# A change to a kernel

A Trainium2 kernel in Tile for eight cores. Each change is traced through the code before it is run; then its result is given, and at the end why.

## The inputs

From the reference program:

~~~python
kernel_name = 'mk_adaln_d1_jaxref_r8_7fcaa9'
~~~

The reference program's inputs, by name, type and shape, before any split over the cores:

~~~text
L0_attn_x: bfloat16 [8, 256, 256]
L0_attn_W_qkv: bfloat16 [8192, 256]
L0_attn_W_z: bfloat16 [4096, 256]
L0_attn_W_b: bfloat16 [32, 256]
L0_attn_W_a: bfloat16 [32, 256]
L0_attn_conv_w: bfloat16 [8192, 4]
L0_attn_dt_bias: bfloat16 [32]
L0_attn_A_log: bfloat16 [32]
L0_attn_norm_w: bfloat16 [128]
L0_attn_W_out: bfloat16 [256, 4096]
L0_ffn_w_gate: bfloat16 [256, 1024]
L0_ffn_w_up: bfloat16 [256, 1024]
L0_ffn_w_down: bfloat16 [1024, 256]
L0_c: bfloat16 [8, 256]
L0_wmod: bfloat16 [256, 1536]
~~~

## The kernel

This version passes the check below.

~~~python
import math
import concourse.bass as bass
from concourse import mybir
BF = mybir.dt.bfloat16
F32 = mybir.dt.float32
OP = mybir.AluOpType
AF = mybir.ActivationFunctionType
AX = mybir.AxisListType
GROUPS = [list(range(8))]
MESH = ("core_a", "core_b", "hbm")
B, T, C = 8, 256, 256
LN_SHIFT = 40.0
def input_shard_spec():
    return {
        "L0_attn_W_z": (MESH, None),
        "L0_attn_W_b": (MESH, None),
        "L0_attn_W_a": (MESH, None),
        "L0_attn_dt_bias": (MESH,),
        "L0_attn_A_log": (MESH,),
        "L0_attn_W_out": (None, MESH),
    }
def kernel(tc, ins, outs):
    nc = tc.nc
    out = outs[0]
    V, S, G, PE, SP = nc.vector, nc.scalar, nc.gpsimd, nc.tensor, nc.sync
    pid = nc.sync.partition_id()
    x_in = ins["L0_attn_x"]
    wqkv_in = ins["L0_attn_W_qkv"]
    conv_in = ins["L0_attn_conv_w"]
    with (
        tc.tile_pool(name="const", bufs=1) as cp,
        tc.tile_pool(name="work", bufs=2) as wk,
        tc.tile_pool(name="inv", bufs=2) as w1,
        tc.tile_pool(name="keep", bufs=8) as kp,
        tc.tile_pool(name="ps", bufs=1, space=bass.MemoryType.PSUM) as pp,
        tc.tile_pool(name="dram", bufs=1, space=bass.MemoryType.DRAM) as dp,
    ):
        raw_cm = tc.tile_pool(name="raw", bufs=1)
        rw = raw_cm.__enter__()
        turn = {}
        def bank(q):
            turn[q] = turn.get(q, -1) + 1
            return q[turn[q] % len(q)]
        def ps(name, q="abcdefgh"):
            q = bank(q)
            return pp.tile([128, 512], F32, name=name, tag="ps" + q)
        def order(later, earlier):
            tc.add_manual_dep(later.ins, earlier.ins.name,
                              mybir.DependencyInfo(mybir.DependencyClass.NoSync, mybir.DependencyReason.DATA),
                              reason="table order")
        def psb(name, q="abcdefgh"):
            q = bank(q)
            return pp.tile([128, 1024], BF, name=name, tag="ps" + q)
        x_sb = rw.tile([128, 16, C], BF, name="x_sb")
        c8 = rw.tile([8, C], BF, name="c8")
        S.preload_act_table_set("natural_log_exp_and_others")
        SP.dma_start(out=c8[:], in_=ins["L0_c"][:])
        for b0, b1 in ((0, 1), (1, 3), (3, 5), (5, 8)):
            SP.dma_start(out=x_sb[:, 2 * b0:2 * b1, :], in_=x_in[b0:b1].rearrange("b (n p) c -> p (b n) c", p=128))
        wmod = rw.tile([128, 2, 1536], BF, name="wmod")
        wmod_v = ins["L0_wmod"].rearrange("(k p) f -> p k f", p=128)
        S.dma_start(out=wmod[:, :, 0:512], in_=wmod_v[:, :, 0:512])
        SP.dma_start(out=wmod[:, :, 512:1536], in_=wmod_v[:, :, 512:1536])
        wba8 = rw.tile([8, C], BF, name="wba8")
        wraw = rw.tile([128, 8, C], BF, name="wraw")
        convw = rw.tile([128, 8, 4], BF, name="convw")
        for base, n, t0 in ((0, 256, 0), (2048, 256, 2), (4096, 512, 4)):
            SP.dma_start(out=wraw[:, t0:t0 + n // 128, :],
                         in_=wqkv_in[bass.ds(pid * n + base, n), :].rearrange("(n p) c -> p n c", p=128))
            SP.dma_start(out=convw[:, t0:t0 + n // 128, :],
                         in_=conv_in[bass.ds(pid * n + base, n), :].rearrange("(n p) c -> p n c", p=128))
        SP.dma_start(out=wba8[0:4], in_=ins["L0_attn_W_b"][:])
        SP.dma_start(out=wba8[4:8], in_=ins["L0_attn_W_a"][:])
        dtb = rw.tile([128, 4], BF, name="dtb")
        alog = rw.tile([128, 4], BF, name="alog")
        SP.dma_start(out=dtb[:], in_=ins["L0_attn_dt_bias"][:].partition_broadcast(128))
        SP.dma_start(out=alog[:], in_=ins["L0_attn_A_log"][:].partition_broadcast(128))
        wzraw = rw.tile([128, 4, C], BF, name="wzraw")
        SP.dma_start(out=wzraw[:], in_=ins["L0_attn_W_z"].rearrange("(n p) c -> p n c", p=128))
        woraw = rw.tile([128, 2, 512], BF, name="woraw")
        SP.dma_start(out=woraw[:], in_=ins["L0_attn_W_out"].rearrange("(n p) d -> p n d", p=128))
        normw = rw.tile([128, 1], BF, name="normw")
        SP.dma_start(out=normw[:], in_=ins["L0_attn_norm_w"][:].rearrange("(p o) -> p o", o=1))
        neg = rw.tile([32, 386], F32, name="neg")
        G.memset(neg[:], -1e30)
        ident = cp.tile([128, 128], BF, name="ident")
        G.memset(ident[:], 0.0)
        G.affine_select(out=ident[:], in_=ident[:], pattern=[[-1, 128]], compare_op=OP.not_equal, fill=1.0,
                        base=0, channel_multiplier=1)
        zero = cp.tile([128, 258], BF, name="zero")
        G.memset(zero[:], 0.0)
        NSYS, N, PITCH, MAT = 128, 16, 2064, 16512
        grow_d = dp.tile([32, 386], F32, name="grow_d")
        SP.dma_start(out=grow_d[:], in_=neg[:])
        sysm = [dp.tile([NSYS * PITCH], BF, name=f"sysm{i}") for i in range(4)]
        sysv = [dp.tile([NSYS * PITCH], BF, name=f"sysv{i}") for i in range(8)]
        def zero_fill(g):
            for t in sysv[2 * g:2 * g + 2]:
                SP.dma_start(out=t[:].rearrange("(p g f) -> p g f", p=128, f=258),
                             in_=zero[:].rearrange("p (o f) -> p o f", o=1).to_broadcast([128, 8, 258]))
        def blocks(t):
            return t[:].rearrange("(s x) -> s x", x=PITCH)[:, 0:N * 128].rearrange("s (a w) -> s a w", w=128)[:, :, 0:N]
        def mats(t, b):
            return t[:].rearrange("(m y) -> m y", y=MAT)[(b % 2) * 8:(b % 2) * 8 + 8, 0:16384].rearrange("m (r w) -> r m w", w=128)
        ptc = psb("ptc")
        for k in range(2):
            PE.transpose(ptc[:, k * 8:k * 8 + 8], c8[:, k * 128:(k + 1) * 128], ident[0:8, 0:8])
        wbaT = rw.tile([128, 2, 8], BF, name="wbaT")
        sc = rw.tile([128, 2, 8], F32, name="sc")
        c_f = rw.tile([128, 2, 8], F32, name="c_f")
        c_e = rw.tile([128, 2, 8], F32, name="c_e")
        sc3 = cp.tile([128, 2, 8, 3], BF, name="sc3")
        res = rw.tile([128, 2, 8], F32, name="res")
        S.copy(c_f[:].rearrange("p k b -> p (k b)"), ptc[:, 0:16])
        S.activation(c_e[:], c_f[:], AF.Abs)
        S.activation(c_e[:], c_e[:], AF.Exp, scale=-1.0)
        S.activation(c_e[:], c_e[:], AF.Ln, bias=1.0)
        V.tensor_scalar(sc[:], c_f[:], 0.0, None, OP.min)
        V.tensor_tensor(sc[:], sc[:], c_e[:], OP.subtract)
        sc_exp = S.activation(sc[:], sc[:], AF.Exp)
        V.tensor_tensor(sc[:], sc[:], c_f[:], OP.mult)
        V.tensor_copy(sc3[:, :, :, 0], sc[:])
        V.tensor_tensor(res[:], sc[:], sc3[:, :, :, 0], OP.subtract)
        V.tensor_copy(sc3[:, :, :, 1], res[:])
        V.tensor_tensor(res[:], res[:], sc3[:, :, :, 1], OP.subtract)
        sc3_last = V.tensor_copy(sc3[:, :, :, 2], res[:])
        half_shift = cp.tile([128, 2], F32, name="half_shift")
        G.memset(half_shift[:, 0:1], -0.5 * LN_SHIFT * math.log(2.0))
        G.memset(half_shift[:, 1:2], 0.5 * LN_SHIFT * math.log(2.0))
        mhalf = cp.tile([128, 1], F32, name="mhalf")
        G.memset(mhalf[:], -0.5)
        ones_bf = cp.tile([128, 1], BF, name="ones_bf")
        G.memset(ones_bf[:], 1.0)
        ones_f = rw.tile([128, 128], F32, name="ones_f")
        G.memset(ones_f[:], 1.0)
        utri = rw.tile([128, 128], F32, name="utri")
        G.affine_select(out=utri[:], in_=ones_f[:], pattern=[[1, 128]], compare_op=OP.is_ge, fill=0.0,
                        base=0, channel_multiplier=-1)
        onehot = cp.tile([8, 2, 128], F32, name="onehot")
        G.memset(onehot[:], 1.0)
        for p in range(2):
            G.affine_select(out=onehot[:, p, :], in_=onehot[:, p, :], pattern=[[1, 128]], compare_op=OP.is_ge,
                            fill=0.0, base=128 * p, channel_multiplier=-32)
            G.affine_select(out=onehot[:, p, :], in_=onehot[:, p, :], pattern=[[-1, 128]], compare_op=OP.is_ge,
                            fill=0.0, base=31 - 128 * p, channel_multiplier=32)
        modT = cp.tile([128, 12, 8], F32, name="modT")
        pm_last = [None]
        def modulation(a0, a1, one):
            pm = ps("pm")
            for blk in range(a0, a1):
                for k in range(2):
                    pm_last[0] = PE.matmul(pm[:, blk * 24:blk * 24 + 24], wmod[:, k, blk * 128:(blk + 1) * 128],
                              sc3[:, k, :, :].rearrange("p b j -> p (b j)"), start=(k == 0), stop=(k == 1))
            V.tensor_reduce(modT[:, a0:a1].rearrange("p a b -> p (a b)"),
                            pm[:, a0 * 24:a1 * 24].rearrange("p (a j) -> p a j", j=3), axis=AX.X, op=OP.add)
            V.tensor_scalar(modT[:, one:one + 2, :], modT[:, one:one + 2, :], 1.0, None, OP.add)
        modulation(0, 4, 2)
        def clamp_gate(ap, shape, pool):
            sg = pool.tile(shape, F32, name=f"sg{shape[0]}", bufs=1)
            V.tensor_scalar(sg[:], ap, 0.0, 2.0, OP.is_ge, OP.mult)
            V.scalar_tensor_tensor(ap, ap, -1.0, ap, OP.mult, OP.max)
            V.tensor_scalar(ap, ap, 0.25, None, OP.max)
            V.scalar_tensor_tensor(ap, sg[:], -1.0, ap, OP.add, OP.mult)
        hT = cp.tile([128, 2, B * T], BF, name="hT")
        mv = rw.tile([128, 16, 2], F32, name="mv")
        rstd = rw.tile([128, 16], F32, name="rstd")
        lnexp = []
        for b in range(B):
            for i in (2 * b, 2 * b + 1):
                st = rw.tile([128, 6], F32, name="st", bufs=8)
                order(V.bn_stats(st[:], x_sb[:, i, :]), sc3_last)
                V.bn_aggr(mv[:, i, :], st[:])
            V.tensor_scalar(rstd[:, 2 * b:2 * b + 2], mv[:, 2 * b:2 * b + 2, 1], 1e-5, None, OP.add)
            order(S.activation(rstd[:, 2 * b:2 * b + 2], rstd[:, 2 * b:2 * b + 2], AF.Ln), sc_exp)
            lnexp.append(S.activation(rstd[:, 2 * b:2 * b + 2], rstd[:, 2 * b:2 * b + 2], AF.Exp, scale=-0.5))
            xn = rw.tile([128, 2, C], BF, name="xn", bufs=8)
            pt = psb("pth")
            for i in range(2):
                V.tensor_scalar(xn[:, i, :], x_sb[:, 2 * b + i, :], mv[:, 2 * b + i, 0:1], rstd[:, 2 * b + i:2 * b + i + 1],
                                OP.subtract, OP.mult)
                for k in range(2):
                    PE.transpose(pt[:, k * 256 + i * 128:k * 256 + (i + 1) * 128], xn[:, i, k * 128:(k + 1) * 128], ident[:])
            S.activation(hT[:, 0, b * T:(b + 1) * T], pt[:, 0:256], AF.Identity,
                         scale=modT[:, 2, b:b + 1], bias=modT[:, 0, b:b + 1])
            S.activation(hT[:, 1, b * T:(b + 1) * T], pt[:, 256:512], AF.Identity,
                         scale=modT[:, 3, b:b + 1], bias=modT[:, 1, b:b + 1])
        wT = cp.tile([128, 2, 1024], BF, name="wT")
        for k in range(2):
            pt = psb("ptw")
            for n in range(8):
                order(PE.transpose(pt[:, n * 128:(n + 1) * 128], wraw[:, n, k * 128:(k + 1) * 128], ident[:]), pm_last[0])
            S.copy(wT[:, k, :], pt[:])
        wzT = cp.tile([128, 2, 512], BF, name="wzT")
        pt = psb("ptz")
        for k in range(2):
            for n in range(4):
                PE.transpose(pt[:, k * 512 + n * 128:k * 512 + (n + 1) * 128], wzraw[:, n, k * 128:(k + 1) * 128], ident[:])
        S.copy(wzT[:].rearrange("p k f -> p (k f)"), pt[:])
        wo = cp.tile([128, 4, C], BF, name="wo")
        pt = psb("pto")
        for h in range(4):
            for n in range(2):
                PE.transpose(pt[:, h * 256 + n * 128:h * 256 + (n + 1) * 128], woraw[:, n, h * 128:(h + 1) * 128], ident[:])
        nwf = cp.tile([128, 1], F32, name="nwf")
        V.tensor_copy(nwf[:], normw[:])
        V.tensor_scalar(wo[:].rearrange("p h c -> p (h c)"), pt[:], nwf[:], None, OP.mult)
        diag = cp.tile([128, 8, 4, 128], BF, name="diag")
        for n in range(8):
            G.affine_select(out=diag[:, n], in_=convw[:, n, :].rearrange("p (j o) -> p j o", o=1).to_broadcast([128, 4, 128]),
                            pattern=[[0, 4], [-1, 128]], compare_op=OP.is_equal, fill=0.0, base=0, channel_multiplier=1)
        ptb = psb("ptb")
        for k in range(2):
            PE.transpose(ptb[:, k * 8:k * 8 + 8], wba8[:, k * 128:(k + 1) * 128], ident[0:8, 0:8])
        V.tensor_copy(wbaT[:].rearrange("p k b -> p (k b)"), ptb[:, 0:16])
        modulation(4, 12, 8)
        clamp_gate(modT[:, 4:6, :], [128, 2, 8], rw)
        bias8 = rw.tile([128, 8], F32, name="bias8")
        G.memset(bias8[:], 0.0)
        V.tensor_copy(bias8[:, 4:8], dtb[:])
        colt = cp.tile([128, 16, 4], F32, name="colt")
        pba = ps("pba")
        for i in range(16):
            for k in range(2):
                PE.matmul(pba[:, i * 8:(i + 1) * 8], hT[:, k, i * 128:(i + 1) * 128], wbaT[:, k, :], start=(k == 0), stop=(k == 1))
        ba = rw.tile([128, 16, 8], F32, name="ba")
        V.tensor_tensor(ba[:], pba[:, 0:128].rearrange("p (i h) -> p i h", h=8),
                        bias8[:].rearrange("p (o h) -> p o h", o=1).to_broadcast([128, 16, 8]), OP.add)
        ab = rw.tile([128, 16, 8], F32, name="ab")
        S.activation(ab[:], ba[:], AF.Abs)
        S.activation(ab[:], ab[:], AF.Exp, scale=-1.0)
        S.activation(ab[:], ab[:], AF.Ln, bias=1.0)
        ea = rw.tile([128, 4], F32, name="ea")
        act_ea = S.activation(ea[:], alog[:], AF.Exp)
        for s_ in lnexp:
            order(act_ea, s_)
        lnb = rw.tile([128, 16, 4], F32, name="lnb")
        V.scalar_tensor_tensor(lnb[:], ba[:, :, 0:4], 0.0, ab[:, :, 0:4], OP.min, OP.subtract)
        spl = rw.tile([128, 16, 4], F32, name="spl")
        V.scalar_tensor_tensor(spl[:], ba[:, :, 4:8], 0.0, ab[:, :, 4:8], OP.max, OP.add)
        ld = rw.tile([128, 16, 4], F32, name="ld")
        V.scalar_tensor_tensor(ld[:], spl[:], -1.0, ea[:].rearrange("p (o h) -> p o h", o=1).to_broadcast([128, 16, 4]),
                               OP.mult, OP.mult)
        ldp = rw.tile([128, 8, 2, 4], F32, name="ldp")
        G.memset(ldp[:], 0.0)
        ldv = ld[:].rearrange("p (b i) h -> p b i h", i=2)
        V.tensor_copy(ldp[:, :, 1, :], ldv[:, :, 0, :])
        ld2 = ld[:].rearrange("p i h -> p (i h)")
        ldp2 = ldp[:].rearrange("p b i h -> p (b i h)")
        pgc = ps("pgc")
        PE.matmul(pgc[:, 0:64], utri[:], ld2, start=True, stop=False)
        PE.matmul(pgc[:, 0:64], ones_f[:], ldp2, start=False, stop=True)
        V.tensor_tensor(colt[:], lnb[:], pgc[:, 0:64].rearrange("p (i h) -> p i h", h=4), OP.subtract)
        pgr = ps("pgr")
        ldr = rw.tile([128, 2, 2, 8, 4], F32, name="ldr")
        G.memset(ldr[:, 1, 0], 0.0)
        G.tensor_copy(ldr[:, 0], ld[:].rearrange("p (b i) h -> p i b h", i=2))
        G.tensor_copy(ldr[:, 1, 1], ldv[:, :, 0, :])
        PE.matmul(pgr[0:64, 0:128], ldr[:, 0].rearrange("p i b h -> p (i b h)"), utri[:], start=True, stop=False)
        PE.matmul(pgr[0:64, 0:128], ldr[:, 1].rearrange("p i b h -> p (i b h)"), ones_f[:], start=False, stop=True)
        grow = rw.tile([64, 128], F32, name="grow")
        V.tensor_copy(grow[:], pgr[0:64, 0:128])
        SP.dma_start(out=grow_d[:, 1:129], in_=grow[0:32])
        SP.dma_start(out=grow_d[:, 129:257], in_=grow[32:64])
        SP.dma_start(out=grow_d[:, 258:386], in_=grow[32:64])
        raw_cm.__exit__(None, None, None)
        p1_cm = tc.tile_pool(name="p1", bufs=2, reuse_waits="tile")
        p1 = p1_cm.__enter__()
        zs = cp.tile([128, 16, 512], BF, name="zs")
        def zgate(before):
            last = None
            for i in range(16):
                pz = ps("pz", "efgh")
                for k in range(2):
                    PE.matmul(pz[:], hT[:, k, i * 128:(i + 1) * 128], wzT[:, k, :], start=(k == 0), stop=(k == 1))
                sl = S.activation(zs[:, i, :], pz[:], AF.Silu)
                for s_ in before:
                    order(sl, s_)
                silus.append(sl)
        silus = []
        tabled = []
        state = {}
        decays = {}
        def decay(b):
            e = p1.tile([128, 4, 386], F32, name="e", bufs=2)
            SP.dma_start(out=e[:].rearrange("p h t -> p (h t)"),
                         in_=grow_d[b * 4:b * 4 + 4, :].rearrange("h t -> (h t)").partition_broadcast(128))
            def colb(i):
                return colt[:, 2 * b + i, :].rearrange("p (h o) -> p h o", o=1).to_broadcast([128, 4, 128])
            G.tensor_tensor(e[:, :, 1:129], e[:, :, 1:129], colb(0), OP.add)
            G.tensor_tensor(e[:, :, 129:257], e[:, :, 129:257], colb(0), OP.add)
            G.tensor_tensor(e[:, :, 258:386], e[:, :, 258:386], colb(1), OP.add)
            for o in (1, 258):
                G.affine_select(out=e[:, :, o:o + 128], in_=e[:, :, o:o + 128], pattern=[[0, 4], [1, 128]],
                                compare_op=OP.is_ge, fill=-1e30, base=0, channel_multiplier=-1)
            d = p1.tile([128, 4, 386], BF, name="d", bufs=3)
            act_d = S.activation(d[:].rearrange("p h t -> p (h t)"), e[:].rearrange("p h t -> p (h t)"), AF.Exp)
            if silus:
                order(act_d, back)
            else:
                tabled.append(act_d)
            decays[b] = d
        def phase1(b):
            q1 = "efgh" if b < 4 and b % 2 else "abcd"
            if b not in decays:
                decay(b)
            d = decays.pop(b)
            qp = p1.tile([128, 8, 260], BF, name="qp")
            G.memset(qp[:, :, 0:4], 0.0)
            for n2 in range(4):
                pq = ps("pq", q1)
                for n in range(2):
                    for k in range(2):
                        ct = 2 * n2 + n
                        PE.matmul(pq[:, n * 256:(n + 1) * 256], wT[:, k, ct * 128:(ct + 1) * 128],
                                  hT[:, k, b * T:(b + 1) * T], start=(k == 0), stop=(k == 1))
                S.copy(qp[:, 2 * n2:2 * n2 + 2, 4:260], pq[:].rearrange("p (n t) -> p n t", n=2))
            qk = p1.tile([128, 4, 256], BF, name="qk")
            sq = p1.tile([128, 4, 256], BF, name="sq", bufs=1)
            for n2 in range(2):
                pc = ps("pc", q1)
                for n in range(2):
                    ct = 2 * n2 + n
                    for j in range(4):
                        PE.matmul(pc[:, n * 256:(n + 1) * 256], diag[:, ct, j, :], qp[:, ct, 1 + j:257 + j],
                                  start=(j == 0), stop=(j == 3))
                V.tensor_copy(qk[:, 2 * n2:2 * n2 + 2, :], pc[:].rearrange("p (n t) -> p n t", n=2))
                V.tensor_tensor(sq[:, 2 * n2:2 * n2 + 2, :], qk[:, 2 * n2:2 * n2 + 2, :], qk[:, 2 * n2:2 * n2 + 2, :], OP.mult)
            pn = ps("pn", q1)
            for i in range(2):
                for ct in range(4):
                    PE.matmul(pn[:, i * 4 + ct:i * 4 + ct + 1], sq[:, ct, i * 128:(i + 1) * 128], ones_bf[:],
                              start=True, stop=True)
            nrm = p1.tile([128, 2, 4], F32, name="nrm")
            V.tensor_scalar(nrm[:], pn[:, 0:8].rearrange("p (i n) -> p i n", n=4), 1e-24, None, OP.max)
            epsq = kp.tile([128, 2, 2], F32, name="epsq")
            V.tensor_scalar(epsq[:], nrm[:, :, 0:2], 1e-6, None, OP.mult)
            nk = p1.tile([128, 2, 2], F32, name="nk")
            lnn = p1.tile([128, 2, 2], F32, name="lnn")
            act_lnn = S.activation(lnn[:], nrm[:, :, 2:4], AF.Ln, scale=2.0 ** LN_SHIFT)
            act_nk = S.activation(nk[:], lnn[:], AF.Exp, scale=0.5, bias=half_shift[:, 0:1])
            rn = p1.tile([128, 2, 2], F32, name="rn")
            V.reciprocal(rn[:], nrm[:, :, 2:4])
            kk0 = p1.tile([128, 2, 256], BF, name="kk0")
            qk0 = p1.tile([128, 2, 256], BF, name="qk0")
            kq1 = p1.tile([128, 2, 2, 128], BF, name="kq1")
            pk0, pq0, pk1 = ps("pk0", q1), ps("pq0", q1), ps("pk1", q1)
            for a in range(2):
                PE.matmul(pk0[:, a * 256:(a + 1) * 256], qk[:, 2 + a, 0:128], qk[:, 2 + a, :], start=True, stop=True)
                PE.matmul(pq0[:, a * 256:(a + 1) * 256], qk[:, 2 + a, 0:128], qk[:, a, :], start=True, stop=True)
                PE.matmul(pk1[:, a * 128:(a + 1) * 128], qk[:, 2 + a, 128:256], qk[:, 2 + a, 128:256], start=True, stop=True)
                PE.matmul(pk1[:, 256 + a * 128:256 + (a + 1) * 128], qk[:, 2 + a, 128:256], qk[:, a, 128:256], start=True, stop=True)
            for a in range(2):
                S.mul(kk0[:, a, :], pk0[:, a * 256:(a + 1) * 256], rn[:, 0, a:a + 1])
            for a in range(2):
                S.mul(kq1[:, :, a, :], pk1[:].rearrange("p (w a t) -> p w a t", w=2, a=2)[:, :, a], rn[:, 1, a:a + 1])
            for a in range(2):
                S.mul(qk0[:, a, :], pq0[:, a * 256:(a + 1) * 256], rn[:, 0, a:a + 1])
            r = kp.tile([128, 2, 512], BF, name="r")
            for i in range(2):
                pv = ps("pv", q1)
                for h in range(4):
                    for j in range(4):
                        PE.matmul(pv[:, h * 128:(h + 1) * 128], qp[:, 4 + h, 1 + j + i * 128:129 + j + i * 128],
                                  diag[:, 4 + h, j, :], start=(j == 0), stop=(j == 3))
                V.tensor_tensor(r[:, i, :].rearrange("p (a f) -> p a f", a=2), pv[:].rearrange("p (a f) -> p a f", a=2),
                                nk[:, i, :].rearrange("p (a o) -> p a o", o=1).to_broadcast([128, 2, 256]), OP.mult)
            for a_ in (act_lnn, act_nk):
                if silus:
                    order(a_, back)
                else:
                    tabled.append(a_)
            at = kp.tile([128, 4, 384], BF, name="at")
            ptile = kp.tile([128, 4, 384], BF, name="ptile")
            for dst, src0, w, off in ((at, kk0, 0, 0), (ptile, qk0, 1, 1)):
                V.tensor_tensor(dst[:, :, 0:256].rearrange("p (a c) t -> p a c t", c=2),
                                src0[:].rearrange("p a (o t) -> p a o t", o=1).to_broadcast([128, 2, 2, 256]),
                                d[:, :, off:off + 256].rearrange("p (a c) t -> p a c t", c=2), OP.mult)
                V.tensor_tensor(dst[:, :, 256:384].rearrange("p (a c) t -> p a c t", c=2),
                                kq1[:, w].rearrange("p a (o t) -> p a o t", o=1).to_broadcast([128, 2, 2, 128]),
                                d[:, :, 257 + off:385 + off].rearrange("p (a c) t -> p a c t", c=2), OP.mult)
            sm = mats(sysm[b // 2], b)
            for i in range(2):
                o = i * 256
                SP.dma_start(out=sm[:, i * 4:(i + 1) * 4, :], in_=at[:, :, o:o + 128])
                G.affine_select(out=at[:, :, o:o + 128].rearrange("p h (q c) -> p h q c", c=N),
                                in_=at[:, :, o:o + 128].rearrange("p h (q c) -> p h q c", c=N),
                                pattern=[[0, 4], [N, 8], [0, N]], compare_op=OP.is_gt, fill=0.0, base=0, channel_multiplier=-1)
            state[b] = (at, ptile, r, epsq)
        def invert(g, E):
            m = w1.tile([128, N, N], BF, name="m")
            SP.dma_start(out=m[:], in_=blocks(sysm[g]))
            v = w1.tile([128, N, N], F32, name="v")
            G.memset(v[:], 0.0)
            G.affine_select(out=v[:], in_=v[:], pattern=[[1, N], [-1, N]], compare_op=OP.not_equal, fill=1.0,
                            base=0, channel_multiplier=0)
            for j in range(N - 1, 0, -1):
                tmp = w1.tile([128, N * N // 4], F32, name="tmp")
                tv = tmp[:, 0:j * (N - j)].rearrange("p (a c) -> p a c", c=N - j)
                E.tensor_tensor(tv, m[:, 0:j, j:j + 1].to_broadcast([128, j, N - j]),
                                v[:, j:j + 1, j:N].to_broadcast([128, j, N - j]), OP.mult)
                E.tensor_tensor(v[:, 0:j, j:N], v[:, 0:j, j:N], tv, OP.subtract)
            vb = w1.tile([128, 2, N, N], BF, name="vb")
            E.tensor_copy(vb[:, 0], v[:])
            E.tensor_copy(vb[:, 1], v[:].rearrange("p a c -> p c a"))
            for w in range(2):
                SP.dma_start(out=blocks(sysv[2 * g + w]), in_=vb[:, w])
        send = [kp.tile([128, 8, 2, 4, 32], BF, name="send", bufs=1), None]
        xts_of = {}
        SETS = 3
        esets = []
        for i in range(SETS):
            one = {}
            for nm, z0, z1 in (("er", 112, 128), ("et", 0, 16), ("e2", 96, 128), ("e2t", 0, 32), ("e4", 64, 128)):
                t = cp.tile([128, 4, 128], BF, name=f"{nm}{i}")
                G.memset(t[:, :, z0:z1], 0.0)
                one[nm] = t
            esets.append(one)
        eturn = [0]
        def prod(q, lhs, rhs, c0, c1):
            p = ps("p4", q)
            n = c1 - c0
            for h in range(4):
                PE.matmul(p[:, h * n:(h + 1) * n], lhs(h), rhs(h)[:, c0:c1], start=True, stop=True)
            return p[:, 0:4 * n].rearrange("p (h t) -> p h t", h=4)
        def newton(b):
            at = state[b][0]
            bt = wk.tile([128, 8, 128], BF, name="bt", bufs=4)
            bm = wk.tile([128, 8, 128], BF, name="bm")
            SP.dma_start(out=bt[:], in_=mats(sysv[b // 2 * 2], b))
            SP.dma_start(out=bm[:], in_=mats(sysv[b // 2 * 2 + 1], b))
            nq = "ab" if b % 2 and b > 2 else "ef"
            for i in range(2):
                e_ = esets[eturn[0] % SETS]
                eturn[0] += 1
                er, et, e2, e2t, e4 = (e_[k] for k in ("er", "et", "e2", "e2t", "e4"))
                x = bt[:, i * 4:(i + 1) * 4, :]
                def hd(t, o=0):
                    return lambda h: t[:, o + h, :]
                ad = lambda h, i=i: at[:, h, i * 256:i * 256 + 128]
                S.copy(er[:, :, 0:112], prod(nq, ad, hd(bm, i * 4), 0, 112))
                S.copy(et[:, :, 16:128], prod(nq, hd(bm, i * 4), ad, 16, 128))
                p = prod(nq, hd(er), hd(bt, i * 4), 16, 128)
                V.tensor_tensor(x[:, :, 16:128], x[:, :, 16:128], p, OP.subtract)
                S.copy(e2[:, :, 0:96], prod(nq, hd(et), hd(er), 0, 96))
                S.copy(e2t[:, :, 32:128], prod(nq, hd(er), hd(et), 32, 128))
                p = prod(nq, hd(e2), hd(bt, i * 4), 32, 128)
                V.tensor_tensor(x[:, :, 32:128], x[:, :, 32:128], p, OP.add)
                S.copy(e4[:, :, 0:64], prod(nq, hd(e2t), hd(e2), 0, 64))
                p = prod(nq, hd(e4), hd(bt, i * 4), 64, 128)
                V.tensor_tensor(x[0:64, :, 64:128], x[0:64, :, 64:128], p[0:64], OP.add)
            xts_of[b] = bt
        def hcol(t, h):
            return t[:, h * 128:(h + 1) * 128]
        def solve(b):
            at, ptile, r, epsq = state.pop(b)
            xt = xts_of.pop(b)
            sq_ = "cd" if b % 2 and b > 2 else "gh"
            def four(lhs, rhs):
                p = ps("p4", sq_)
                for h in range(4):
                    PE.matmul(p[:, h * 128:(h + 1) * 128], lhs(h), rhs(h), start=True, stop=True)
                return p
            w = wk.tile([128, 2, 512], BF, name="w")
            pw = four(lambda h: xt[:, h, :], lambda h: hcol(r[:, 0], h))
            S.copy(w[:, 0, :], pw[:])
            px = four(lambda h: at[:, h, 128:256], lambda h: hcol(w[:, 0], h))
            r1 = wk.tile([128, 512], BF, name="r1")
            V.tensor_tensor(r1[:], r[:, 1, :], px[:], OP.subtract)
            pw = four(lambda h: xt[:, 4 + h, :], lambda h: hcol(r1, h))
            S.copy(w[:, 1, :], pw[:])
            og = wk.tile([128, 2, 512], BF, name="og")
            for i in range(2):
                po = ps("pO", sq_)
                for h in range(4):
                    hs = slice(h * 128, (h + 1) * 128)
                    if i == 0:
                        PE.matmul(po[:, hs], ptile[:, h, 0:128], w[:, 0, hs], start=True, stop=True)
                    else:
                        PE.matmul(po[:, hs], ptile[:, h, 128:256], w[:, 0, hs], start=True, stop=False)
                        PE.matmul(po[:, hs], ptile[:, h, 256:384], w[:, 1, hs], start=False, stop=True)
                ms = wk.tile([128, 2, 2], F32, name="ms")
                ms4 = ms[:].rearrange("p a c -> p (a c)")
                if False:
                    o2 = wk.tile([128, 512], BF, name="o2")
                    S.activation(o2[:], po[:], AF.Square)
                    o2v = o2[:].rearrange("p (h d) -> p h d", h=4)
                    oa = o2v[:, :, 0:64]
                    ob = wk.tile([128, 4, 32], F32, name="ob")
                    G.tensor_tensor(oa, o2v[:, :, 0:64], o2v[:, :, 64:128], OP.add)
                    G.tensor_tensor(ob[:], o2v[:, :, 0:32], o2v[:, :, 32:64], OP.add)
                    V.tensor_reduce(ms4, ob[:], axis=AX.X, op=OP.add)
                else:
                    junk = wk.tile([128, 128], BF, name="junk", bufs=1)
                    for h in range(4):
                        S.activation(junk[:], po[:, h * 128:(h + 1) * 128], AF.Square, accum_out=ms4[:, h:h + 1])
                V.scalar_tensor_tensor(ms[:], ms[:], 1.0 / 128, epsq[:, i, :].rearrange("p (a o) -> p a o", o=1).to_broadcast([128, 2, 2]),
                                       OP.mult, OP.add)
                S.activation(ms[:], ms[:], AF.Ln, scale=2.0 ** LN_SHIFT)
                S.activation(ms[:], ms[:], AF.Exp, scale=-0.5, bias=half_shift[:, 1:2])
                if False:
                    zg = zs[:, 2 * b + i, :].rearrange("p (h d) -> p h d", h=4)
                    G.tensor_tensor(zg, zg, ms4.rearrange("p (h o) -> p h o", o=1).to_broadcast([128, 4, 128]), OP.mult)
                    V.tensor_tensor(og[:, i, :], po[:], zs[:, 2 * b + i, :], OP.mult)
                else:
                    for h in range(4):
                        hs = slice(h * 128, (h + 1) * 128)
                        V.scalar_tensor_tensor(og[:, i, hs], po[:, hs], ms4[:, h:h + 1], zs[:, 2 * b + i, hs], OP.mult, OP.mult)
            pT = psb("pT", sq_)
            for i in range(2):
                for h in range(4):
                    PE.transpose(pT[:, h * 256 + i * 128:h * 256 + (i + 1) * 128], og[:, i, h * 128:(h + 1) * 128], ident[:])
            ogT = wk.tile([128, 4, 256], BF, name="ogT")
            V.tensor_copy(ogT[:].rearrange("p h t -> p (h t)"), pT[:])
            pu = ps("pu", sq_)
            for cb in range(2):
                for h in range(4):
                    PE.matmul(pu[:, cb * 256:(cb + 1) * 256], wo[:, h, cb * 128:(cb + 1) * 128], ogT[:, h, :],
                              start=(h == 0), stop=(h == 3))
            for cb in range(2):
                S.mul(send[b // 4][:, :, cb, b % 4, :], pu[:, cb * 256:(cb + 1) * 256].rearrange("p (r t) -> p r t", r=8),
                      modT[:, 4 + cb, b:b + 1])
        recv = [None, None]
        def exchange(p):
            recv[p] = fp.tile([128, 8, 2, 4, 32], BF, name="recv", bufs=1)
            with tc.collective(replica_groups=GROUPS, shared_outs=[recv[p][:]], sems=1) as cc:
                (sem,) = cc.sems
                inc = cc.remote_dma_broadcast_einops(
                    recv[p][:].rearrange("p r a b t -> p r (a b t)"), send[p][:].rearrange("p r a b t -> p r (a b t)"),
                    remote_sem=sem, rearrange="R p S f -> S p R f")
                cc.wait_inc(sem, inc, acquire=[recv[p][:]])
        mine = [None, None]
        every = [None, None]
        def ffn(p):
            fq = "abef" if p == 0 else "abcdefgh"
            mine[p] = fp.tile([128, C], BF, name="mine")
            every[p] = fp.tile([128, 8, C], BF, name="every")
            pa = ps("pxa", fq)
            for cb in range(2):
                for r_ in range(8):
                    PE.matmul(pa[:, cb * 128:(cb + 1) * 128], recv[p][:, r_, cb].rearrange("p b t -> p (b t)"), ident[:],
                              start=(r_ == 0), stop=(r_ == 7))
            x2 = fp.tile([128, C], F32, name="x2")
            V.tensor_tensor(x2[:], x_own[:, p, :], pa[:, 0:256], OP.add)
            st = fp.tile([128, 6], F32, name="st")
            mv2 = fp.tile([128, 2], F32, name="mv2")
            rs2 = fp.tile([128, 1], F32, name="rs2")
            V.bn_stats(st[:], x2[:])
            V.bn_aggr(mv2[:], st[:])
            V.tensor_scalar(rs2[:], mv2[:, 1:2], 1e-5, None, OP.add)
            G.tensor_tensor(rs2[:], rs2[:], mhalf[:], OP.pow)
            xn2 = fp.tile([128, C], BF, name="xn2")
            V.tensor_scalar(xn2[:], x2[:], mv2[:, 0:1], rs2[:], OP.subtract, OP.mult)
            pt = psb("pt2", fq)
            for k in range(2):
                PE.transpose(pt[:, k * 128:(k + 1) * 128], xn2[:, k * 128:(k + 1) * 128], ident[:])
            h2f = fp.tile([128, 2, 4, 32], F32, name="h2f")
            h2 = fp.tile([128, 2, 4, 32], BF, name="h2")
            def mb(base):
                return modT[:, base:base + 2, 4 * p:4 * p + 4].rearrange("p k (b o) -> p k b o", o=1).to_broadcast([128, 2, 4, 32])
            V.tensor_tensor(h2f[:], pt[:, 0:256].rearrange("p (k b t) -> p k b t", k=2, b=4), mb(8), OP.mult)
            V.tensor_tensor(h2[:], h2f[:], mb(6), OP.add)
            h2v = h2[:].rearrange("p k b t -> p k (b t)")
            ha = fp.tile([128, 2, 4, 128], F32, name="ha")
            gs = fp.tile([128, 2, 512], F32, name="gs")
            hh = gs[:].rearrange("p k (r t) -> p k r t", r=4)
            for blk in range(2):
                for f in range(2):
                    pgu = ps("pgu", fq)
                    for q in range(2):
                        for g_, wsrc in ((0, wg), (1, wu)):
                            for k in range(2):
                                PE.matmul(pgu[:, g_ * 256 + q * 128:g_ * 256 + (q + 1) * 128],
                                          wsrc[:, k, blk * 512:(blk + 1) * 512].rearrange("p (i r) -> p r i", r=4)[:, 2 * f + q, :],
                                          h2v[:, k, :], start=(k == 0), stop=(k == 1))
                    sv = gs[:, blk, f * 256:(f + 1) * 256]
                    if p == 1:
                        S.activation(sv, pgu[:, 0:256], AF.Silu)
                    else:
                        S.activation(sv, pgu[:, 0:256], AF.Abs)
                        S.activation(sv, sv, AF.Exp, scale=-1.0)
                        S.activation(sv, sv, AF.Ln, bias=1.0)
                        V.scalar_tensor_tensor(sv, pgu[:, 0:256], 0.0, sv, OP.min, OP.subtract)
                        S.activation(sv, sv, AF.Exp)
                        V.tensor_tensor(sv, sv, pgu[:, 0:256], OP.mult)
                    V.tensor_tensor(sv, sv, pgu[:, 256:512], OP.mult)
                    S.activation(ha[:, blk, 2 * f:2 * f + 2, :].rearrange("p r t -> p (r t)"), sv, AF.Abs)
            mx = fp.tile([128, 2, 2, 128], F32, name="mx")
            mn = fp.tile([128, 2, 2, 128], F32, name="mn")
            th = fp.tile([128, 2, 128], F32, name="th")
            t2 = fp.tile([128, 2, 128], F32, name="t2")
            hs = fp.tile([128, 2, 4, 128], BF, name="hs")
            for blk in range(2):
                for f in range(2):
                    V.tensor_tensor(mx[:, blk, f], ha[:, blk, 2 * f], ha[:, blk, 2 * f + 1], OP.max)
                    V.tensor_tensor(mn[:, blk, f], ha[:, blk, 2 * f], ha[:, blk, 2 * f + 1], OP.min)
                V.tensor_tensor(th[:, blk], mx[:, blk, 0], mx[:, blk, 1], OP.min)
                V.tensor_tensor(t2[:, blk], mn[:, blk, 0], mn[:, blk, 1], OP.max)
                V.tensor_tensor(th[:, blk], th[:, blk], t2[:, blk], OP.max)
                V.tensor_tensor(ha[:, blk], ha[:, blk], th[:, blk].rearrange("p (o t) -> p o t", o=1).to_broadcast([128, 4, 128]), OP.is_ge)
                V.tensor_tensor(hs[:, blk], ha[:, blk], hh[:, blk], OP.mult)
            pd = ps("pd", fq)
            n_ = 0
            for blk in range(2):
                for q in range(4):
                    PE.matmul(pd[:, 0:256], hs[:, blk, q, :], wd[:, blk, q, :], start=(n_ == 0), stop=(n_ == 7))
                    n_ += 1
            yo = fp.tile([128, C], F32, name="yo")
            V.tensor_tensor(yo[:], gbt[:, p, :], pd[:, 0:256], OP.mult)
            V.tensor_tensor(mine[p][:], yo[:], x2[:], OP.add)
        def gather(p):
            with tc.collective(replica_groups=GROUPS, shared_outs=[every[p][:]], sems=1) as cc:
                (sem,) = cc.sems
                inc = cc.remote_dma_broadcast_einops(every[p][:], mine[p][:], remote_sem=sem, repeat="R p f -> S p R f")
                cc.wait_inc(sem, inc, acquire=[every[p][:]])
            for bl in range(4):
                SP.dma_start(out=out[4 * p + bl].rearrange("(r i) c -> i r c", r=8), in_=every[p][bl * 32:(bl + 1) * 32])
        zero_fill(0)
        zero_fill(1)
        for b in range(4):
            phase1(b)
            if b % 2:
                invert(b // 2, V)
        wmodg = wk.tile([128, 2, 256], BF, name="wmodg", bufs=1)
        SP.dma_start(out=wmodg[:], in_=wmod_v[:, :, 1280:1536])
        pg = ps("pg", "efgh")
        n = 0
        for j in range(3):
            for k in range(2):
                PE.matmul(pg[0:8, 0:256], sc3[:, k, :, j], wmodg[:, k, :], start=(n == 0), stop=(n == 5))
                n += 1
        gbrow = wk.tile([8, 256], F32, name="gbrow", bufs=1)
        V.tensor_copy(gbrow[:], pg[0:8, 0:256])
        clamp_gate(gbrow[:], [8, 256], wk)
        gbt = cp.tile([128, 2, 256], F32, name="gbt")
        for p in range(2):
            pgb = ps("pgb", "efgh")
            PE.matmul(pgb[:, 0:256], onehot[:, p, :], gbrow[:], start=True, stop=True)
            V.tensor_copy(gbt[:, p, :], pgb[:, 0:256])
        zgate(tabled)
        back = S.preload_act_table_set("natural_log_exp_and_others")
        for s_ in silus:
            order(back, s_)
        zero_fill(2)
        zero_fill(3)
        newton(0)
        phase1(4)
        solve(0)
        newton(1)
        phase1(5)
        invert(2, V)
        solve(1)
        newton(2)
        phase1(6)
        solve(2)
        phase1(7)
        invert(3, V)
        newton(3)
        solve(3)
        p1_cm.__exit__(None, None, None)
        fp_cm = tc.tile_pool(name="ffn", bufs=1, reuse_waits="tile")
        fp = fp_cm.__enter__()
        wg = fp.tile([128, 2, 1024], BF, name="wg")
        SP.dma_start(out=wg[:], in_=ins["L0_ffn_w_gate"].rearrange("(k p) f -> p k f", p=128))
        x_own = fp.tile([128, 2, C], BF, name="x_own")
        for b in range(B):
            SP.dma_start(out=x_own[(b % 4) * 32:(b % 4) * 32 + 32, b // 4, :], in_=x_in[b, bass.ds(pid * 32, 32), :])
        wu = fp.tile([128, 2, 1024], BF, name="wu")
        SP.dma_start(out=wu[:], in_=ins["L0_ffn_w_up"].rearrange("(k p) f -> p k f", p=128))
        wd = fp.tile([128, 2, 4, C], BF, name="wd")
        SP.dma_start(out=wd[:], in_=ins["L0_ffn_w_down"].rearrange("(k p r) c -> p k r c", p=128, r=4))
        exchange(0)
        send[1] = kp.tile([128, 8, 2, 4, 32], BF, name="send", bufs=1)
        newton(4)
        newton(5)
        solve(4)
        newton(6)
        newton(7)
        solve(5)
        solve(6)
        solve(7)
        ffn(0)
        exchange(1)
        gather(0)
        ffn(1)
        gather(1)
        fp_cm.__exit__(None, None, None)
~~~

## The check

Each version is built for the chip and then run in the instruction-level simulator with its race detector on. The run must end, and the outputs must be finite and agree with the reference within bounds. A version can fail by a data race, a semaphore race, a deadlock, NaN or inf, wrong values, a read of memory that it has not written, or a refusal by the build. The simulator fills memory that was never written with NaN and refuses most reads of bytes that still belong to an earlier tile. Tile gives a tile its slot at its first write; tiles of one tag take their slots in the order in which the code first writes them, while other ready work may be reordered; a deadlock over slots is found when the kernel is built.

## Change 1, to the kernel above

~~~diff
--- before.py
+++ after.py
@@ -386,24 +386,53 @@
                                 in_=at[:, :, o:o + 128].rearrange("p h (q c) -> p h q c", c=N),
                                 pattern=[[0, 4], [N, 8], [0, N]], compare_op=OP.is_gt, fill=0.0, base=0, channel_multiplier=-1)
             state[b] = (at, ptile, r, epsq)
-        def invert(g, E):
-            m = w1.tile([128, N, N], BF, name="m")
-            SP.dma_start(out=m[:], in_=blocks(sysm[g]))
-            v = w1.tile([128, N, N], F32, name="v")
+        def invert(g, E, s0=0, s1=NSYS):
+            ns = s1 - s0
+            m = w1.tile([128, 272], BF, name="m")
+            SP.dma_start(out=m[0:ns, 0:256].rearrange("p (a w) -> p a w", w=N), in_=blocks(sysm[g])[s0:s1])
+            v = w1.tile([128, 272], F32, name="v")
             G.memset(v[:], 0.0)
-            G.affine_select(out=v[:], in_=v[:], pattern=[[1, N], [-1, N]], compare_op=OP.not_equal, fill=1.0,
+            vf = v[:, 0:256].rearrange("p (a w) -> p a w", w=N)
+            G.affine_select(out=vf, in_=vf, pattern=[[1, N], [-1, N]], compare_op=OP.not_equal, fill=1.0,
                             base=0, channel_multiplier=0)
-            for j in range(N - 1, 0, -1):
-                tmp = w1.tile([128, N * N // 4], F32, name="tmp")
-                tv = tmp[:, 0:j * (N - j)].rearrange("p (a c) -> p a c", c=N - j)
-                E.tensor_tensor(tv, m[:, 0:j, j:j + 1].to_broadcast([128, j, N - j]),
-                                v[:, j:j + 1, j:N].to_broadcast([128, j, N - j]), OP.mult)
-                E.tensor_tensor(v[:, 0:j, j:N], v[:, 0:j, j:N], tv, OP.subtract)
+            def diag_view(t, n):
+                x = 17 * n
+                q = N // n
+                return t[0:ns, 0:q * x].rearrange("p (q x) -> p q x", x=x)[:, :, 0:16 * n].rearrange("p q (a w) -> p q a w", w=N)
+            mq, vq = diag_view(m, 4)[:, :, :, 0:4], diag_view(v, 4)[:, :, :, 0:4]
+            for j in range(3, 0, -1):
+                tmp = w1.tile([128, 16], F32, name="tmp4")
+                tv = tmp[0:ns, 0:4 * j * (4 - j)].rearrange("p (q a c) -> p q a c", q=4, c=4 - j)
+                sh = [ns, 4, j, 4 - j]
+                E.tensor_tensor(tv, mq[:, :, 0:j, j:j + 1].to_broadcast(sh), vq[:, :, j:j + 1, j:4].to_broadcast(sh), OP.mult)
+                E.tensor_tensor(vq[:, :, 0:j, j:4], vq[:, :, 0:j, j:4], tv, OP.subtract)
+            for n in (4, 8):
+                q = 8 // n
+                mv_, vv = diag_view(m, 2 * n), diag_view(v, 2 * n)
+                tmp = w1.tile([128, 512], F32, name="tmp8", bufs=1)
+                wt = w1.tile([128, 64], F32, name="wt", bufs=1)
+                tn = tmp[0:ns, 0:q * n ** 3].rearrange("p (q b c d) -> p q b c d", q=q, b=n, c=n)
+                wn = wt[0:ns, 0:q * n * n].rearrange("p (q b c) -> p q b c", q=q, b=n)
+                sh = [ns, q, n, n, n]
+                u12, v11, v12, v22 = mv_[:, :, 0:n, n:2 * n], vv[:, :, 0:n, 0:n], vv[:, :, 0:n, n:2 * n], vv[:, :, n:2 * n, n:2 * n]
+                def rows(t, k):
+                    return t[:, k].rearrange("p b (o d) -> p b o d", o=1).to_broadcast([ns, n, n, n])
+                def cols(t, k):
+                    return t[:, k].rearrange("p d c -> p c d").rearrange("p (o c) d -> p o c d", o=1).to_broadcast([ns, n, n, n])
+                for k in range(q):
+                    E.scalar_tensor_tensor(tn[:, k], rows(u12, k), -1.0, cols(v22, k), OP.mult, OP.mult)
+                for k in range(q):
+                    E.tensor_reduce(wn[:, k], tn[:, k], axis=AX.X, op=OP.add)
+                for k in range(q):
+                    E.tensor_tensor(tn[:, k], rows(v11, k), cols(wn, k), OP.mult)
+                for k in range(q):
+                    E.tensor_reduce(v12[:, k], tn[:, k], axis=AX.X, op=OP.add)
             vb = w1.tile([128, 2, N, N], BF, name="vb")
-            E.tensor_copy(vb[:, 0], v[:])
-            E.tensor_copy(vb[:, 1], v[:].rearrange("p a c -> p c a"))
+            vi = v[0:ns, 0:256].rearrange("p (a w) -> p a w", w=N)
+            E.tensor_copy(vb[0:ns, 0], vi)
+            E.tensor_copy(vb[0:ns, 1], vi.rearrange("p a c -> p c a"))
             for w in range(2):
-                SP.dma_start(out=blocks(sysv[2 * g + w]), in_=vb[:, w])
+                SP.dma_start(out=blocks(sysv[2 * g + w])[s0:s1], in_=vb[0:ns, w])
         send = [kp.tile([128, 8, 2, 4, 32], BF, name="send", bufs=1), None]
         xts_of = {}
         SETS = 3
~~~

### Trace

1. Hunks, in the diff's order.
   - `invert` gains `s0`, `s1` and `ns`.
   - `m` and `v` grow from 256 to 272 columns. Tag `tmp` gives way to `tmp4` (2 slots), `tmp8` and `wt` (1 slot each).
   - `diag_view` is new.
   - A 4x4 back-substitution replaces the 16x16 one.
   - Two merge rounds (n = 4, 8) use `scalar_tensor_tensor`, `tensor_reduce` and `tensor_tensor`.
   - The copies into `vb` and the two stores take row ranges.
   - No PSUM bank and no explicit semaphore is touched.

2. Row ranges. Both calls are `invert(b // 2, V)` and `invert(3, V)`/`invert(2, V)`, so s0 = 0, s1 = 128 and ns = 128. `blocks(sysm[g])[0:128]` is the whole view, [128, 16, 16], and `m[0:ns, 0:256]` viewed with w=16 has the same shape. The stores likewise cover all 128 systems.

3. Does any view read `m[:, 256:272]`, which the load never writes?
   - `diag_view(m, 4)`: x = 68, q = 4. Element (q, a, w) lies at 68q + 16a + w, and block q starts at row 4q, column 4q = 64q + 4q. With `0:4` the last index is 204 + 48 + 3 = 255.
   - `diag_view(m, 8)`: x = 136, q = 2, and `u12` takes rows 0:4, columns 4:8. For k = 1 the last index is 136 + 48 + 7 = 191.
   - `diag_view(m, 16)`: x = 272, q = 1, and `u12` ends at 7*16 + 15 = 127.
   
   No read reaches the padding. `v` is fully written by `G.memset(v[:], 0.0)` anyway.

4. Is the 4x4 stage right?
   - j = 3: rows 0:3 lose m[a,3]*v[3,3], with `tv` holding 4*3*1 = 12 elements.
   - j = 2: v[2, 2:4] is final, and `tv` has 4*2*2 = 16, exactly the tile.
   - j = 1: 4*1*3 = 12.
   
   This is back-substitution on a unit upper triangular block, starting from the identity that `affine_select` sets where a = c. Each tensor has partitions plus three free dims (q, a, c).

5. Is the merge algebra right? The upper right block must be -V11 U12 V22.
   - `rows(u12, k)` gives u12[b,d] over c. `cols(v22, k)` turns (d, c) into (c, d) and broadcasts over b, giving v22[d,c]. The reduction over the innermost d gives wn[b,c] = -(U12 V22).
   - Next, `rows(v11, k)` times `cols(wn, k)` sums v11[b,d] wn[d,c] into `v12`.
   - n = 4: q = 2, `tn` uses 2*64 = 128 columns, `wn` 32. n = 8: q = 1, 512 and 64, which fill both tiles exactly.
   - `v22` in round n = 8 is the lower 8x8, finished by round n = 4, k = 1. Accumulation is in fp32, so no low-precision reduction appears.

6. Ordering: `tmp8` and `wt` have one slot each, and the n = 8 round takes the slots of the n = 4 round. All the arithmetic is on `V`; the last readers of the earlier tiles are V reductions that depend on nothing later. Tile derives the release waits from those accesses. No cycle forms, and the same-engine read-after-write hazard that the Trainium skill warns of on VectorE gets Tile's semaphores.

7. Space needs bytes, padded to 32.
   - `w1` before: 2*(512+1024+256+1024) = 5632. After: 2*(544+1088+64+1024) + 2048 + 256 = 7744.
   - `const`: 61056. `work`: 30016. `keep`: 256+16384+24576+24576+4096 = 69888.
   - `p1`: 12352+9312+8320+4096+2048+256+6144 = 42528. `ffn`: 28672+13920 = 42592. `raw` is smaller, roughly 39 KB.
   - Peak: 61056+30016+69888+7744+42592 = 211296.
   
   The Trainium skill (SBUF) gives about 208 KiB usable = 212992. About 1.7 KB remains, apart from any small constants the builder places. It fits, narrowly.

8. Operand shapes of each new V instruction.
   - `tensor_tensor(tn[:, k], rows(v11, k), cols(wn, k), OP.mult)`: three free dims [n, n, n]. The Trainium skill's page on DVE scalar operands names `s3s3d3_tt` as three 3-D patterns, so this form holds it. The loop over k keeps q out of the pattern.
   - `tensor_reduce(wn[:, k], tn[:, k], axis=AX.X ...)`: 3-D (or merged) input, 2-D output; ordinary.
   - `scalar_tensor_tensor(tn[:, k], rows(u12, k), -1.0, cols(v22, k), OP.mult, OP.mult)`: can its patterns merge to fewer dims? `tn[:, k]` is contiguous. `rows(u12, k)` has steps 16, 0, 1 and cannot merge. `cols(v22, k)` has steps 0, 1, 16 and cannot merge. Two inputs therefore need three free dims each, plus an immediate and two ops.

9. Does the instruction have room for that? The same page says of `s3s3d3_tt` that it has no immediates. A 64-byte instruction with three 3-D patterns thus leaves no immediate field, while this one needs the fp32 -1.0 and a second op on top. That points to a layout with fewer dims per pattern for `scalar_tensor_tensor`.

   The unchanged calls are consistent with it: `lnb`, `spl` and `ld` use [128,16,4], `ms` uses [128,2,2], and `og`, `sv` and `clamp_gate` use one or two free dims. None has three. The kernel's 3-free-dim products (such as `dst[...]` with "p a c t") are all plain `tensor_tensor`. The printed text does not state the exact limit of `scalar_tensor_tensor`, so this is an inference, though a direct one.

10. Remaining places. `vb[0:ns, 1]` from `vi.rearrange("p a c -> p c a")` is the former copy with row step 16, same bytes. Inputs all start at partition 0, so no cross-quadrant hazard arises. Mixing bf16 `u12` with fp32 `v22` is no different in kind from the mixed `tensor_tensor` inputs in step 4, since streams are converted to fp32.

11. Weighing. Algebra, indices, slots and space close. What stays open is the legality of a `scalar_tensor_tensor` with an immediate and three unmergeable free dims on both inputs; if it is refused, that happens at build, before anything runs. The narrow space margin would give the same outcome. The forecast is a build refusal, with a pass as the main alternative.

Verdict before the run: the build refuses it (chance of passing: 42 in 100).

### Result

The version was refused by the build.

~~~text
AssertionError: scalar_tensor_tensor: in0 lowers to [[272, 128], [16, 4], [0, 4], [1, 4]], which has 3 free dimensions of more than one element; the compiler back end takes at most two besides the partition dimension (contiguous dimensions merge: slice or rearrange the operand so that they do, or issue one scalar_tensor_tensor per outer index) (the compiler back end: "ScalarTensorTensor instruction requires 2D or 3D inputs")
~~~

## Trying a fix

Steps 8, 9 and 11 found it: in0, `rows(u12, k)`, lowers to [16, 4], [0, 4], [1, 4], three free dimensions where `scalar_tensor_tensor` takes two. The sign must leave this product; a plain `tensor_tensor` holds the shape, and negating the reduced `wn` restores it. No other printed call repeats the slip.

~~~diff
--- before.py
+++ after.py
@@ -421,7 +421,8 @@
                     return t[:, k].rearrange("p d c -> p c d").rearrange("p (o c) d -> p o c d", o=1).to_broadcast([ns, n, n, n])
                 for k in range(q):
-                    E.scalar_tensor_tensor(tn[:, k], rows(u12, k), -1.0, cols(v22, k), OP.mult, OP.mult)
+                    E.tensor_tensor(tn[:, k], rows(u12, k), cols(v22, k), OP.mult)
                 for k in range(q):
                     E.tensor_reduce(wn[:, k], tn[:, k], axis=AX.X, op=OP.add)
+                E.tensor_scalar(wt[0:ns, 0:q * n * n], wt[0:ns, 0:q * n * n], -1.0, None, OP.mult)
                 for k in range(q):
                     E.tensor_tensor(tn[:, k], rows(v11, k), cols(wn, k), OP.mult)
~~~

The first product becomes the form that already serves the second, and the contiguous negation over `wt` has one free dimension. It covers both k blocks before `cols(wn, k)` reads them, so `v12` still receives -V11 U12 V22. No tile is added. The first refusal may have hidden the space check, where about 1.7 KB remains by the trace's count; that margin is the main risk, and a pass is likely. Chance of passing: 87 in 100.

The patched version passed the check.

The patched version passed the check but was not run on a chip. The pass confirms that the build takes the three-free-dimension `tensor_tensor` and that the space total fits. The patch cures the fault for the check. It keeps the merge rounds and adds no tile, giving up only the fused sign: each round gains one `tensor_scalar` over `wt`. Neither edit was tested alone. The try's "The sign must leave this product" is too strong: the message also allows one `scalar_tensor_tensor` per outer index, which would keep the sign there.

## Why change 1 failed

The deciding rule comes from the build's message: `scalar_tensor_tensor` takes at most two free dimensions of more than one element besides the partition dimension, counted after contiguous ones merge.

Before the change the rule did not apply in `invert`, because its elimination loop used only `tensor_tensor`. The older `scalar_tensor_tensor` calls elsewhere keep to two free dimensions, for example [128, 16, 4] for `lnb`.

On a chip. The build refuses this version, so no program exists and nothing reaches a chip.

The trace in hindsight. The forecast was right and for the right cause. Step 8 decided it with "steps 16, 0, 1 and cannot merge". Step 9 inferred the limit from the missing immediates of `s3s3d3_tt` and from the older calls. It called this an inference; the message confirms the limit, not that reason for it.

Step 6 is false in "the last readers of the earlier tiles are V reductions": that holds for `tmp8`, but the last reader of `wt` is `E.tensor_tensor(tn[:, k], rows(v11, k), cols(wn, k), OP.mult)`. It is on `V` as well, so the finding stands.

Step 7's space doubt is settled: the patched version keeps the same tiles and was built. Its pass also bears out the index and algebra steps in the simulator, with the minus sign applied to `wt` after the first reduction.

To carry over. Wherever a `scalar_tensor_tensor` is written, with broadcasts or without, lower each operand to its steps and counts and check that at most two free dims of more than one element remain after contiguous ones merge. Three free dims that pass in `tensor_tensor` are no evidence for it.
